# A change to a kernel

A Trainium2 kernel in raw Bass. Each change is traced through the code before it is run; then its result is given, and at the end why.

## The inputs

The reference program's inputs, by name, type and shape:

~~~text
L0_attn_x: float32 [32, 256, 128]
L0_attn_w_qkv: float32 [384, 128]
L0_attn_w_out: float32 [128, 128]
L0_attn_b_out: float32 [128]
L0_attn_random_features: float32 [64, 8]
L0_ffn_wqkv: float32 [2, 128, 1536]
L0_ffn_q_scale: float32 [2, 64]
L0_ffn_k_scale: float32 [2, 64]
L0_ffn_wo: float32 [2, 512, 128]
L0_ffn_ln_g: float32 [2, 128]
L0_ffn_ln_b: float32 [2, 128]
L0_ffn_w1: float32 [2, 128, 682]
L0_ffn_b1: float32 [2, 682]
L0_ffn_w2: float32 [2, 341, 128]
L0_ffn_b2: float32 [2, 128]
~~~

## The kernel

This version passes the check below. Parts that the changes do not touch are left out, as marked.

~~~python
from contextlib import ExitStack
import numpy as np
import concourse.bass as bass
from concourse import mybir
F32 = mybir.dt.float32
BF16 = mybir.dt.bfloat16
ALU = mybir.AluOpType
ACT = mybir.ActivationFunctionType
AX = mybir.AxisListType
P = 128
TPB = 2
ROWS = 257
HEADS_A, DIM_A, FEAT = 16, 8, 64
GH = 8
HEADS, DH, WIN = 8, 64, 64
UH = 4
EPS_LN, EPS_A = 1e-5, 1e-6
MASKED = -2.0 ** 100
# ... lines 19 to 32 left out
def window_masks():
# ... lines 34 to 36 left out
    before = np.where(i > j, MASKED, 0.0)
    odd = np.concatenate([before, own], 1)
    even = np.concatenate([own, before], 1)
    first = np.concatenate([own, np.full((WIN, WIN), MASKED)], 1)
    both = [np.concatenate([first, odd], 0), np.concatenate([even, odd], 0)]
# ... lines 42 to 49 left out
def build(nc, x, w_qkv, w_out, b_out, rf, wqkv, q_scale, k_scale, wo, ln_g, ln_b, w1, b1, w2, b2, out,
          upto=5):
    B, N, D = x.shape
    assert N == TPB * P and D == P
    L, _, QKV = wqkv.shape
    INNER = QKV // 3
# ... lines 56 to 65 left out
    with ExitStack() as ctx:
        def sb(name, shape, dt=F32):
            return ctx.enter_context(nc.sbuf_tensor(name, shape, dt))
        def sem(name):
            return ctx.enter_context(nc.semaphore(name))
        x1_d = nc.dram_tensor("x1_d", [B, N, D], F32, kind="Internal").ap()
        y_d = [nc.dram_tensor(f"y{n}_d", [B, ROWS, D], F32, kind="Internal").ap() for n in range(2 * L)]
        ident = sb("ident", [P, P])
# ... lines 74 to 87 left out
        wo_s = sb("wo_s", [P, L, INNER // P, D])
# ... lines 89 to 97 left out
        bank = [pairs[n // 2][:, 512 * (n % 2):512 * (n % 2) + 512] for n in range(8)]
# ... lines 99 to 107 left out
        def load(eng, dst, src):
            eng.dma_start(dst, src).then_inc(w_in, 16)
            n_w[0] += 16
        block = ctx.enter_context(nc.Block())
        def setup_sync(sp):
# ... lines 113 to 141 left out
            for n in range(2 * L):
                sp.dma_start(y_d[n][:, 0, :], zrow[:, :]).then_inc(zero_out, 16)
        def setup_gpsimd(pool):
            nc.gpsimd.memset(ident[:], 0.0).then_inc(set_c, 1)
# ... lines 146 to 149 left out
        def setup_vector(dve):
# ... lines 151 to 153 left out
            nc.vector.tensor_copy(ident_b[:], ident[:]).then_inc(set_done, 1)
# ... lines 155 to 167 left out
            nc.vector.memset(vt[:], 1.0).then_inc(set_done, 1)
            nc.vector.memset(ve[:], 1.0).then_inc(set_done, 1)
        N_SET = 1 + 4 * L + 4 + 4
        def setup_tensor(pe):
            pe.wait_ge(set_c, 2)
            pe.wait_ge(w_in, n_w[0])
            for c in range(4):
                nc.tensor.transpose(bank[c][:, 0:P], wq_raw[:, c, :], ident[:]).then_inc(set_ps, 1)
        def setup_done(eng):
            eng.wait_ge(set_done, N_SET)
            eng.wait_ge(set_c, 3)
            eng.wait_ge(w_in, n_w[0])
# ... lines 180 to 212 left out
        FT = 2 * TPB
        f_h = sb("f_h", [P, 2, FT, D])
        f_y = sb("f_y", [P, 2, FT, D])
        f_x1 = sb("f_x1", [P, 2, FT, D])
# ... lines 217 to 233 left out
        yt = sb("yt", [P, 2, TPB, D])
        hT = sb("hT", [P, N])
# ... lines 236 to 245 left out
        qrot = sb("qrot", [P, TPB, INNER])
        krot = sb("krot", [P, TPB, INNER])
        qT = sb("qT", [P, TPB, 4, P])
        kT = sb("kT", [P, 4, TPB, P])
        vt = sb("vt", [P, 2, TPB, HEADS, DH + 1])
        ve = sb("ve", [P, 2, HEADS, DH + 1])
        mx = sb("mx", [P, 2, UH])
        nb = sb("nb", [P, 2, UH])
        pr = sb("pr", [P, 2, UH, P])
        pT = sb("pT", [P, 2, UH, P])
# ... lines 256 to 266 stand in the diff
        def until(eng, s, v):
            if isinstance(v, int) and v <= 0:
                return
            eng.wait_ge(s, v)
        def apart(eng):
            eng.sem_inc(passed, 1)
        def inv_std(pool, ve, rs, mv, stats_ready, v, ve_sem, rs_sem):
            until(pool, stats_ready, v)
            apart(pool)
            nc.gpsimd.tensor_scalar(ve, mv, EPS_LN, None, ALU.add).then_inc(ve_sem, 1)
            pool.wait_ge(ve_sem, v)
            nc.gpsimd.tensor_tensor(rs, ve, half_neg[:, 0:ve.shape[-1]], ALU.pow).then_inc(rs_sem, 1)
        def stats(dve, src, st, mv, tiles, st_sem, v, mv_sem):
            for t in range(tiles):
                nc.vector.bn_stats(st[:, t, :], src[:, t, :]).then_inc(st_sem, 1)
# ... lines 282 to 299 left out
        def par_of(i, odd):
            return i % 2 if isinstance(i, int) else int(odd)
        def a_sync(sp, i, ahead, now, behind, odd=True):
# ... lines 303 to 318 left out
        def a_pool(pool, i, ahead, now, behind, odd=True):
# ... lines 320 to 322 left out
            if behind:
                n = i - 1
                inv_std(pool, a_ve2[:], a_rs2[:], a_mv2[:, :, 1], A["mv2"], n + 1, A["ve2"], A["rs2"])
                pool.wait_ge(A["yn"], n + 1)
                pool.wait_ge(A[f"xr_in{1 - p}"], 16 * half_count(n))
                until(pool, A[f"out{1 - p}"], 32 * (half_count(n) - 1))
                nc.gpsimd.tensor_tensor(a_x1[:, 1 - p], a_y2[:], xr[:, 1 - p], ALU.add).then_inc(A["x1"], 1)
                inv_std(pool, a_ve3[:], a_rs3[:], a_mv3[:, :, 1], A["mv3"], n + 1, A["ve3"], A["rs3"])
        def a_act(act, i, ahead, now, behind, odd=True):
# ... lines 332 to 339 left out
            if now:
                act.wait_ge(A["xT_ps"], i + 1)
                nc.scalar.copy(a_xT[:], bank[6][:, 0:N]).then_inc(A["xT"], 1)
# ... lines 343 to 363 left out
            if behind:
                act.wait_ge(A["oT_ps"], n + 1)
                nc.scalar.copy(a_oT[:], bank[6][:, 0:N]).then_inc(A["oT"], 1)
# ... lines 367 to 371 left out
        def a_pe(pe, i, ahead, now, behind, odd=True):
# ... lines 373 to 426 left out
            if behind:
# ... lines 428 to 433 left out
                m.then_inc(A["o_ps"], 1)
                pe.wait_ge(A["o"], n + 1)
                pe.wait_ge(A["v"], i + 1 if now else i)
                for t in range(TPB):
                    m = nc.tensor.transpose(bank[6][:, t * P:(t + 1) * P], a_o[:, t, :], ident[:])
                m.then_inc(A["oT_ps"], 1)
                pe.wait_ge(A["oT"], n + 1)
# ... lines 441 to 443 left out
                m.then_inc(A["w_ps"], 1)
# ... lines 445 to 450 left out
        def a_dve(dve, i, ahead, now, behind, odd=True):
            p = par_of(i, odd)
            n = i - 1
            if ahead:
                dve.wait_ge(A[f"x_in{1 - p}"], 16 * half_count(i + 1))
# ... lines 456 to 465 left out
            if ahead:
                dve.wait_ge(A["rs"], i + 2)
# ... lines 468 to 473 left out
                dve.sem_inc(A["xn"], 1)
            if behind:
                o = bank[7][:, 160:448].rearrange("p (h c) -> p h c", c=9)
                rd = a_rd[:].rearrange("p t h -> p (t h)")
                dve.wait_ge(A["o_ps"], n + 1)
                nc.vector.tensor_scalar(rd, o[:, :, 8], EPS_A, None, ALU.add).then_inc(A["rd"], 1)
# ... lines 480 to 486 left out
                dve.wait_ge(A["w_ps"], n + 1)
                nc.vector.tensor_tensor(a_y[:], bank[6][:, N:2 * N].rearrange("p (t d) -> p t d", d=D),
                                        bout[:].unsqueeze(1).broadcast_to([P, TPB, D]), ALU.add).then_inc(A["y"], 1)
# ... lines 490 to 495 left out
                j.then_inc(A["yn"], 1)
# ... lines 497 to 499 left out
                until(dve, A[f"out{1 - p}"], 32 * (half_count(n) - 1))
                for t in range(TPB):
                    j = normal(a_yo[:, 1 - p], a_x1[:, 1 - p], a_mv3, a_rs3, t)
                j.then_inc(A["yo"], 1)
# ... lines 504 to 510 stand in the diff
                until(sp, T["hT_ps"], 2 * (n - 1))
                for c, row in ((0, 1), (1, 0)):
                    sp.dma_start(hs[:, p, :, 64 * c:64 * c + 64],
                                 y_d[2 * l][bass.ds(i, 1), row:row + N, 64 * c:64 * c + 64].rearrange(
                                     "b (t p) d -> p (b t) d", p=P)).then_inc(T[f"h_in{p}"], 16)
            if behind:
                b = i - 1
                n = l * B + b
# ... lines 519 to 531 stand in the diff
                for t in range(TPB):
                    pool.wait_ge(T["ss"], 2 * n + t + 1)
                    apart(pool)
                    nc.gpsimd.tensor_scalar(ss[:, p, t, :], ss[:, p, t, :], 1e-24, None, ALU.max
                                            ).then_inc(T["ssm"], 1)
                    pool.wait_ge(T["ssm"], 2 * n + t + 1)
# ... lines 538 to 541 left out
                    rotary(nc.gpsimd, pool, qraw[:, t, :], m1q, m2q, qrot[:, t, :], l, 0, t, T["qm"],
                           2 * (2 * n + t + 1), T["qT_ps"], 2 * (n - 1) + t + 1 if not isinstance(n, int) or n else 0,
                           T["qrot"])
        def rotary(on, eng, src, m1, m2, dst, l, a, t, m_sem, m_count, read_sem, read_count, done):
# ... lines 546 to 551 left out
                sin = ltab[:, l, a + 1, t, 32 * c:32 * c + 32].unsqueeze(1).broadcast_to([P, HEADS, DH // 2])
                on.tensor_tensor(d4[:, :, c, :], s4[:, :, 1 - c, :], sin, ALU.mult).then_inc(m_sem, 1)
# ... lines 554 to 560 stand in the diff
            def exps(u):
                act.wait_ge(T["nb"], 4 * n + u + 1)
                until(act, T["pT_ps"], 4 * n + u - 1)
                for j in range(UH):
                    h = 2 * j + u % 2
                    e = nc.scalar.activation(pr[:, u % 2, j, :], bank[u % 2][:, j * P:(j + 1) * P], ACT.Exp,
                                             bias=nb[:, u % 2, j:j + 1], scale=rr[:, 1 - p, u // 2, h:h + 1])
                e.then_inc(T["p"], 1)
            def qk_in(t):
                act.wait_ge(T["q_ps"], 2 * n1 + t + 1)
                until(act, T["qrot"], 2 * (n1 - 1) + t + 1 if not isinstance(n1, int) or n1 else 0)
                nc.scalar.copy(qraw[:, t, :], bank[6 + t][:])
                until(act, T["ss"], 2 * n1 + t)
                nc.scalar.activation(sq[:, 0:INNER], bank[6 + t][:], ACT.Square).then_inc(T["q"], 1)
                act.wait_ge(T["k_ps"], 2 * n1 + t + 1)
                until(act, T["kn"], 2 * (n1 - 1) + t + 1 if not isinstance(n1, int) or n1 else 0)
                nc.scalar.copy(kraw[:, t, :], bank[7 - t][:])
                nc.scalar.activation(sq[:, INNER:], bank[7 - t][:], ACT.Square).then_inc(T["k"], 1)
            def v_in(t):
                act.wait_ge(T["v_ps"], 2 * n1 + t + 1)
                until(act, T["o_ps"], 4 * (n1 - 1))
                v = bank[6 + t][:].rearrange("p (h d) -> p h d", d=DH)
# ... lines 583 to 625 stand in the diff
            def peak(u):
                dve.wait_ge(T["s_ps"], 4 * n + u + 1)
# ... lines 628 to 632 left out
                                               in1=rr[:, 1 - p, u // 2, u % 2:HEADS:2], op0=ALU.mult, op1=ALU.mult
                                               ).then_inc(T["nb"], 1)
# ... lines 635 to 647 stand in the diff
            def squares(t):
                dve.wait_ge(T["k"], 2 * n1 + t + 1)
                nc.vector.tensor_reduce(ss[:, p, t, :], sq[:].rearrange("p (h d) -> p h d", d=DH), AX.X, ALU.add
                                        ).then_inc(T["ss"], 1)
            def keys(t):
                dve.wait_ge(T["rr"], 2 * n1 + t + 1)
                until(dve, T["krot"], 2 * n1 + t)
                nc.vector.tensor_tensor(kn[:].rearrange("p (h d) -> p h d", d=DH),
                                        kraw[:, t, :].rearrange("p (h d) -> p h d", d=DH),
                                        rr[:, p, t, HEADS:].unsqueeze(2).broadcast_to([P, HEADS, DH]), ALU.mult
                                        ).then_inc(T["kn"], 1)
# ... lines 659 to 701 stand in the diff
            def turn(src, t, b, into):
                for j in range(4):
                    m = nc.tensor.transpose(bank[b][:, j * P:(j + 1) * P], src[:, t, j * P:(j + 1) * P], ident[:])
                m.then_inc(into, 1)
            def project(t):
                pe.wait_ge(T["hT"], 2 * n1 + t + 1)
                if t == 0:
                    until(pe, T["k"], 2 * n1)
                else:
                    pe.wait_ge(T["k"], 2 * n1 + 1)
                nc.tensor.matmul(bank[6 + t][:], hT[:, t * P:(t + 1) * P], wqkv_s[:, l, 0:INNER],
                                 start=True, stop=True).then_inc(T["q_ps"], 1)
                until(pe, T["v"], 2 * n1 + t)
                nc.tensor.matmul(bank[7 - t][:], hT[:, t * P:(t + 1) * P], wqkv_s[:, l, INNER:2 * INNER],
                                 start=True, stop=True).then_inc(T["k_ps"], 1)
                pe.wait_ge(T["q"], 2 * n1 + t + 1)
                nc.tensor.matmul(bank[6 + t][:], hT[:, t * P:(t + 1) * P], wqkv_s[:, l, 2 * INNER:],
                                 start=True, stop=True).then_inc(T["v_ps"], 1)
            def scores(u):
                t, b = u // 2, bank[u % 2]
                pe.wait_ge(T["qT"], 2 * n + t + 1)
                pe.wait_ge(T["kT"], 2 * n + t + 1)
                until(pe, T["p"], 4 * n + u - 1)
                nc.tensor.matmul(b[:], ident_b[:], masks[:, t, :], start=True, stop=False, skip_group_check=True)
                for j in range(UH):
                    r, c = 64 * (u % 2), j
                    own = kT[r:r + 64, c, 1 - t, :]
                    for w in range(2):
                        q = qT[r:r + 64, t, c, 64 * w:64 * w + 64]
# ... lines 731 to 733 left out
                        elif t == 0:
                            nc.tensor.matmul(o[:, 0:64], q, own[:, 0:64], start=False, stop=True,
                                             skip_group_check=True)
                        else:
                            both = kT[r:r + 64, c, :, :].rearrange("p t (w k) -> p (t w) k", k=64)[:, 0:4:3, :]
                            nc.tensor.matmul(o, q, both, start=False, stop=True, skip_group_check=True)
# ... lines 740 to 851 stand in the diff
                for c, row in ((0, 1), (1, 0)):
                    sp.dma_start(f_h[:, p, tt, 64 * c:64 * c + 64],
                                 y_d[2 * l + 1][bass.ds(b, 1), row:row + N, 64 * c:64 * c + 64].rearrange(
                                     "b (t p) d -> p (b t) d", p=P)).then_inc(G[f"in{p}"], 16)
                sp.dma_start(f_y[:, p, tt, :], y_d[2 * l + 1][bass.ds(b, 1), 1:ROWS, :].rearrange(
                    "b (t p) d -> p (b t) d", p=P)).then_inc(G[f"in{p}"], 16)
                if l == L - 1:
                    sp.dma_start(f_x1[:, p, tt, :], x1_d[bass.ds(b, 1)].rearrange("b (t p) d -> p (b t) d", p=P)
                                 ).then_inc(G[f"in{p}"], 16)
        def f_in_count(l, i):
            return 96 * (M // 2 * l) + (96 if l < L - 1 else 128) * half_count(i)
        def f_store(sp, l, i, odd=False):
            p = par_of(i, odd)
            m = l * M + i
            src, ready = (f_o, "o") if l == L - 1 else (f_yn, "yn")
            until(sp, G[ready], i + 1 if l == L - 1 else m + 1)
            for k in range(2):
                tt = slice(TPB * k, TPB * k + TPB)
                if l == L - 1:
                    dst = out[bass.ds(2 * i + k, 1)]
                else:
                    dst = y_d[2 * l + 2][bass.ds(2 * i + k, 1), 1:ROWS, :]
                sp.dma_start(dst.rearrange("b (t p) d -> p (b t) d", p=P), src[:, p, tt, :]
                             ).then_inc(G[f"out{p}"], 16)
        def f_pool(pool, l, i, odd=False):
            p = par_of(i, odd)
            m = l * M + i
            inv_std(pool, f_ve[:], f_rs[:], f_mv[:, :, 1], G["mv"], m + 1, G["ve"], G["rs"])
            until(pool, G["yn"], m - 1)
            nc.gpsimd.tensor_tensor(f_yb[:, p], f_y[:, p], b2_s[:, l, :].unsqueeze(1).broadcast_to([P, FT, D]),
                                    ALU.add).then_inc(G["yb"], 1)
        def f_pool_end(pool, l, i, odd=False):
            if l == L - 1:
                p = par_of(i, odd)
                inv_std(pool, f_ve2[:], f_rs2[:], f_mv2[:, :, 1], G["mv2"], i + 1, G["ve2"], G["rs2"])
                pool.wait_ge(G["ln"], i + 1)
                until(pool, G[f"out{p}"], 32 * (M // 2 * l) + 32 * (half_count(i) - 1))
                nc.gpsimd.tensor_tensor(f_o[:, p], f_ln[:], f_x1[:, p], ALU.add).then_inc(G["o"], 1)
        def f_act(act, l, i, odd=False):
            m = l * M + i
            for c in range(HC):
                w = HW[c]
                act.wait_ge(G["g_ps"], HC * m + c + 1)
                until(act, G["u"], HC * m + c - 1)
                nc.scalar.activation(f_g[0:w, c % 2, :], bank[2 + c % 2][0:w, :], ACT.Gelu,
                                     bias=b1_s[0:w, l, 1, c:c + 1]).then_inc(G["g"], 1)
        def f_dve_in(dve, l, i, odd=False):
            p = par_of(i, odd)
            m = l * M + i
            dve.wait_ge(G[f"in{p}"], f_in_count(l, i))
            until(dve, G["rs"], m)
            stats(dve, f_h[:, p], f_st, f_mv, FT, G["st"], FT * (m + 1), G["mv"])
            dve.wait_ge(G["rs"], m + 1)
            until(dve, G["hT_ps"], m)
            for t in range(FT):
                j = normal(f_xn, f_h[:, p], f_mv, f_rs, t)
            j.then_inc(G["xn"], 1)
        def f_dve_turned(dve, l, i, odd=False):
            p = par_of(i, odd)
            m = l * M + i
            dve.wait_ge(G["hT_ps"], m + 1)
            until(dve, G["a_ps"], HC * (m - 1))
            nc.vector.tensor_scalar(f_hT[:, p, :], bank[0][:], lngb[:, l, 0:1], lngb[:, l, 1:2], ALU.mult, ALU.add
                                    ).then_inc(G["hT"], 1)
        def f_dve_gate(dve, l, i, odd=False):
            p = par_of(i, odd)
            m = l * M + i
            until(dve, G["w_ps"], m - 1)
            for c in range(HC):
                w = HW[c]
                dve.wait_ge(G["g"], HC * m + c + 1)
                dve.wait_ge(G["a_ps"], HC * m + c + 1)
                nc.vector.scalar_tensor_tensor(out=f_u[0:w, p, c, :], in0=bank[4 + c % 2][0:w, :],
                                               scalar=b1_s[0:w, l, 0, c:c + 1], in1=f_g[0:w, c % 2, :],
                                               op0=ALU.add, op1=ALU.mult).then_inc(G["u"], 1)
        def f_dve_out(dve, l, i, odd=False):
            p = par_of(i, odd)
            m = l * M + i
            dve.wait_ge(G["yb"], m + 1)
            dve.wait_ge(G["w_ps"], m + 1)
# ... lines 932 to 935 left out
            nc.vector.tensor_tensor(f_yn[:, p].rearrange("p t d -> p (t d)"), f_yb[:, p].rearrange("p t d -> p (t d)"),
                                    bank[6 + p][:], ALU.add).then_inc(G["yn"], 1)
            if l == L - 1:
                dve.wait_ge(G["yn"], m + 1)
# ... lines 940 to 946 left out
        def f_pe_turn(pe, l, i, odd=False):
            m = l * M + i
            pe.wait_ge(G["xn"], m + 1)
            until(pe, G["hT"], m)
            for t in range(FT):
                j = nc.tensor.transpose(bank[0][:, t * P:(t + 1) * P], f_xn[:, t, :], ident[:])
            j.then_inc(G["hT_ps"], 1)
        def f_pe_up(pe, l, i, odd=False):
            p = par_of(i, odd)
            m = l * M + i
            pe.wait_ge(G["hT"], m + 1)
            for c in range(HC):
                w = HW[c]
                k = HC * m + c
                until(pe, G["g"], k - 1 if c else k)
                nc.tensor.matmul(bank[2 + c % 2][0:w, :], w1_s[:, l, HID + c * P:HID + c * P + w], f_hT[:, p, :],
                                 start=True, stop=True).then_inc(G["g_ps"], 1)
                until(pe, G["u"], k - 1 if c else k)
                nc.tensor.matmul(bank[4 + c % 2][0:w, :], w1_s[:, l, c * P:c * P + w], f_hT[:, p, :],
                                 start=True, stop=True).then_inc(G["a_ps"], 1)
        def f_pe_down(pe, l, i, odd=False):
            p = par_of(i, odd)
            m = l * M + i
            pe.wait_ge(G["u"], HC * (m + 1))
            until(pe, G["yn"], m - 1)
            for t in range(FT):
                for c in range(HC):
# ... lines 974 to 987 stand in the diff
        def _(sp):
            setup_sync(sp)
            steps(sp, lambda *a, **k: a_sync(sp, *a, **k))
            for p in range(2):
                sp.wait_ge(A[f"out{p}"], 16 * B)
            sp.wait_ge(zero_out, 16 * 2 * L)
# ... lines 994 to 1012 stand in the diff
        @block.gpsimd
        def _(pool):
            setup_gpsimd(pool)
            setup_done(pool)
            steps(pool, lambda *a, **k: a_pool(pool, *a, **k))
            for l in range(L):
# ... lines 1019 to 1029 stand in the diff
            steps(act, lambda *a, **k: a_act(act, *a, **k))
            for l in range(L):
# ... lines 1032 to 1039 stand in the diff
            setup_done(dve)
            steps(dve, lambda *a, **k: a_dve(dve, *a, **k))
            for l in range(L):
# ... lines 1043 to 1057 stand in the diff
            setup_done(pe)
            steps(pe, lambda *a, **k: a_pe(pe, *a, **k))
            for l in range(L):
# ... lines 1061 to 1072 stand in the diff
def kernel(**inputs):
    import numpy as _np
    import concourse.bacc as _bacc
# ... lines 1076 to 1088 left out
~~~

## The check

Each version is built for the chip and then run in the instruction-level simulator with its race detector on. The run must end, and the outputs must be finite and agree with the reference within bounds. A version can fail by a data race, a semaphore race, a deadlock, NaN or inf, wrong values, a read of memory that it has not written, or a refusal by the build. The simulator fills memory that was never written with NaN and refuses most reads of bytes that still belong to an earlier tile.

## Change 1, to the kernel above

~~~diff
--- before.py
+++ after.py
@@ -256,11 +256,11 @@
         rl = sb("rl", [P, 2, UH])
         ot = sb("ot", [P, TPB, INNER])
         oT = sb("oT", [P, TPB, 4, P])
-        yn = sb("yn", [P, TPB, D])
+        yn = sb("yn", [P, 2, TPB, D])
         T = {k: sem("T_" + k) for k in (
             "h_in0", "h_in1", "y_in0", "y_in1", "hT_ps", "hT", "q_ps", "k_ps", "v_ps", "q", "k", "v", "ss", "rr",
             "kn", "km", "krot", "qm", "qrot", "qT_ps", "qT", "kT_ps", "kT", "s_ps", "mx", "nb", "p", "pT_ps", "pTa",
-            "pTb", "o_ps", "rl", "o", "oT_ps", "oT", "w_ps", "yn", "out", "ssm")}
+            "pTb", "o_ps", "rl", "o", "oT_ps", "oT", "w_ps", "yn", "out0", "out1", "ssm")}
         G = {k: sem("F_" + k) for k in (
             "in0", "in1", "st", "mv", "ve", "rs", "xn", "hT_ps", "hT", "g_ps", "a_ps", "g", "u", "yb", "w_ps", "yn",
             "st2", "mv2", "ve2", "rs2", "ln", "o", "out0", "out1")}
@@ -504,7 +504,7 @@
         def half_count(n):
             return n // 2 + 1
         MASK_FIRST = True
-        def t_sync(sp, l, i, now, behind, odd=True):
+        def t_sync(sp, l, i, now, behind, tail, odd=True):
             p = par_of(i, odd)
             if now:
                 n = l * B + i
@@ -519,13 +519,13 @@
                 until(sp, T["yn"], 2 * (n - 1))
                 sp.dma_start(yt[:, 1 - p], y_d[2 * l][bass.ds(b, 1), 1:ROWS, :].rearrange(
                     "b (t p) d -> p (b t) d", p=P)).then_inc(T[f"y_in{1 - p}"], 16)
-        def t_store(sp, l, i, odd=True):
-            b = i - 1
-            n = l * B + b
-            sp.wait_ge(T["yn"], 2 * (n + 1))
-            sp.dma_start(y_d[2 * l + 1][bass.ds(b, 1), 1:ROWS, :].rearrange("b (t p) d -> p (b t) d", p=P), yn[:]
-                         ).then_inc(T["out"], 16)
-        def t_pool(pool, l, i, now, behind, odd=True):
+            if tail:
+                b = i - 2
+                n = l * B + b
+                sp.wait_ge(T["yn"], 2 * (n + 1))
+                sp.dma_start(y_d[2 * l + 1][bass.ds(b, 1), 1:ROWS, :].rearrange("b (t p) d -> p (b t) d", p=P),
+                             yn[:, p]).then_inc(T[f"out{p}"], 16)
+        def t_pool(pool, l, i, now, behind, tail, odd=True):
             p = par_of(i, odd)
             if now:
                 n = l * B + i
@@ -554,7 +554,7 @@
             eng.wait_ge(m_sem, m_count)
             until(eng, read_sem, read_count)
             on.tensor_tensor(dst, m1[:], m2[:], ALU.add).then_inc(done, 1)
-        def t_act(act, l, i, now, behind, odd=True):
+        def t_act(act, l, i, now, behind, tail, odd=True):
             p = par_of(i, odd)
             n1 = l * B + i
             n = n1 - 1
@@ -583,43 +583,44 @@
                 nc.scalar.copy(vt[:, p, t, :, 0:DH], v)
                 r = 64 * (1 - t)
                 nc.scalar.copy(ve[r:r + 64, p, :, 0:DH], v[r:r + 64]).then_inc(T["v"], 1)
-            if behind:
-                for t in range(TPB):
-                    act.wait_ge(T["qT_ps"], 2 * n + t + 1)
-                    nc.scalar.copy(qT[:, t].rearrange("p j n -> p (j n)"), bank[2][:]).then_inc(T["qT"], 1)
+            def turned_q(t):
+                act.wait_ge(T["qT_ps"], 2 * n + t + 1)
+                nc.scalar.copy(qT[:, t].rearrange("p j n -> p (j n)"), bank[2][:]).then_inc(T["qT"], 1)
+            def turned_p(u):
+                act.wait_ge(T["pT_ps"], 4 * n + u + 1)
+                until(act, T["o_ps"], 4 * n + u - 1)
+                nc.scalar.copy(pT[:, 1].rearrange("p j n -> p (j n)"), bank[3][:]).then_inc(T["pTb"], 1)
+            def turned_o(k, t):
+                act.wait_ge(T["oT_ps"], 2 * k + t + 1)
+                nc.scalar.copy(oT[:, t].rearrange("p j n -> p (j n)"), bank[2][:]).then_inc(T["oT"], 1)
             if now:
                 for t in range(TPB):
                     act.wait_ge(T["hT_ps"], 2 * n1 + t + 1)
                     until(act, T["v_ps"], 2 * n1 - 1 + t)
                     nc.scalar.copy(hT[:, t * P:(t + 1) * P], bank[2 + t][:, 0:P]).then_inc(T["hT"], 1)
             if behind:
+                turned_q(0)
+            if now:
+                qk_in(0)
+                v_in(0)
+            if tail:
+                turned_o(n - 1, 1)
+            if behind:
                 exps(0)
-            if now:
-                qk_in(0)
-            if behind:
                 exps(1)
-            if now:
-                v_in(0)
+                turned_q(1)
+            if now:
+                qk_in(1)
+            if behind:
+                turned_p(1)
+            if now:
+                v_in(1)
             if behind:
                 exps(2)
-                act.wait_ge(T["pT_ps"], 4 * n + 2)
-                until(act, T["o_ps"], 4 * n)
-                nc.scalar.copy(pT[:, 1].rearrange("p j n -> p (j n)"), bank[3][:]).then_inc(T["pTb"], 1)
-            if now:
-                qk_in(1)
-            if behind:
+                turned_o(n, 0)
                 exps(3)
-            if now:
-                v_in(1)
-            if behind:
-                act.wait_ge(T["oT_ps"], 2 * n + 1)
-                nc.scalar.copy(oT[:, 0].rearrange("p j n -> p (j n)"), bank[3][:]).then_inc(T["oT"], 1)
-                act.wait_ge(T["pT_ps"], 4 * n + 4)
-                act.wait_ge(T["o_ps"], 4 * n + 2)
-                nc.scalar.copy(pT[:, 1].rearrange("p j n -> p (j n)"), bank[2][:]).then_inc(T["pTb"], 1)
-                act.wait_ge(T["oT_ps"], 2 * n + 2)
-                nc.scalar.copy(oT[:, 1].rearrange("p j n -> p (j n)"), bank[2][:]).then_inc(T["oT"], 1)
-        def t_dve(dve, l, i, now, behind, odd=True):
+                turned_p(3)
+        def t_dve(dve, l, i, now, behind, tail, odd=True):
             p = par_of(i, odd)
             n1 = l * B + i
             n = n1 - 1
@@ -635,13 +636,14 @@
             def turned(u):
                 dve.wait_ge(T["pT_ps"], 4 * n + u + 1)
                 until(dve, T["o_ps"], 4 * n + u - 1)
-                nc.vector.tensor_copy(pT[:, 0].rearrange("p j n -> p (j n)"), bank[2][:]).then_inc(T["pTa"], 1)
-            def divide(u):
+                nc.vector.tensor_copy(pT[:, 0].rearrange("p j n -> p (j n)"), bank[2 + u // 2][:]
+                                      ).then_inc(T["pTa"], 1)
+            def divide(k, u):
                 o = bank[4 + u % 2][:, 0:UH * (DH + 1)].rearrange("p (j d) -> p j d", d=DH + 1)
-                dve.wait_ge(T["o_ps"], 4 * n + u + 1)
+                dve.wait_ge(T["o_ps"], 4 * k + u + 1)
                 nc.vector.reciprocal(rl[:, u % 2, :], o[:, :, DH]).then_inc(T["rl"], 1)
-                dve.wait_ge(T["rl"], 4 * n + u + 1)
-                until(dve, T["oT_ps"], 2 * (n - 1) + u // 2 + 1)
+                dve.wait_ge(T["rl"], 4 * k + u + 1)
+                until(dve, T["oT_ps"], 2 * (k - 1) + u // 2 + 1)
                 nc.vector.tensor_tensor(ot[:, u // 2].rearrange("p (j c d) -> p j c d", c=2, d=DH)[:, :, u % 2, :],
                                         o[:, :, 0:DH], rl[:, u % 2, :].unsqueeze(2).broadcast_to([P, UH, DH]),
                                         ALU.mult).then_inc(T["o"], 1)
@@ -659,43 +661,46 @@
                 dve.wait_ge(T["kn"], 2 * n1 + t + 1)
                 rotary(nc.vector, dve, kn[:], m1k, m2k, krot[:, t, :], l, 2, t, T["km"], 2 * (2 * n1 + t + 1),
                        T["kT_ps"], 2 * (n1 - 1) + t + 1 if not isinstance(n1, int) or n1 else 0, T["krot"])
-            def residual(t):
+            def residual(k, t, q):
                 if t == 0:
-                    dve.wait_ge(T[f"y_in{1 - p}"], 16 * half_count(n))
-                    until(dve, T["out"], 16 * n)
-                dve.wait_ge(T["w_ps"], 2 * n + t + 1)
-                nc.vector.tensor_tensor(yn[:, t, :], yt[:, 1 - p, t, :], bank[3][:, 0:D], ALU.add
+                    dve.wait_ge(T[f"y_in{q}"], 16 * half_count(k))
+                    until(dve, T[f"out{q}"], 16 * (half_count(k) - 1))
+                dve.wait_ge(T["w_ps"], 2 * k + t + 1)
+                nc.vector.tensor_tensor(yn[:, q, t, :], yt[:, q, t, :], bank[2 + t][:, 0:D], ALU.add
                                         ).then_inc(T["yn"], 1)
-            if behind:
-                for t in range(TPB):
-                    dve.wait_ge(T["kT_ps"], 2 * n + t + 1)
-                    nc.vector.tensor_copy(kT[:, :, 1 - t, :], bank[3][:].rearrange("p (j n) -> p j n", n=P)
-                                          ).then_inc(T["kT"], 1)
+            def turned_k(t):
+                dve.wait_ge(T["kT_ps"], 2 * n + t + 1)
+                nc.vector.tensor_copy(kT[:, :, 1 - t, :], bank[3][:].rearrange("p (j n) -> p j n", n=P)
+                                      ).then_inc(T["kT"], 1)
+            if tail:
+                divide(n - 1, 3)
+            if behind:
+                turned_k(0)
                 peak(0)
+            if tail:
+                residual(n - 1, 1, p)
+            if now:
+                squares(0)
+            if behind:
                 peak(1)
+                turned_k(1)
                 turned(0)
             if now:
-                squares(0)
+                keys(0)
+            if behind:
+                divide(n, 0)
+            if now:
+                squares(1)
             if behind:
                 peak(2)
-            if now:
-                keys(0)
-            if behind:
-                divide(0)
+                divide(n, 1)
                 peak(3)
                 turned(2)
-                divide(1)
-            if now:
-                squares(1)
-            if behind:
-                divide(2)
-                residual(0)
+                residual(n, 0, 1 - p)
+                divide(n, 2)
             if now:
                 keys(1)
-            if behind:
-                divide(3)
-                residual(1)
-        def t_pe(pe, l, i, now, behind, odd=True):
+        def t_pe(pe, l, i, now, behind, tail, odd=True):
             p = par_of(i, odd)
             n1 = l * B + i
             n = n1 - 1
@@ -740,112 +745,131 @@
                 m.then_inc(T["s_ps"], 1)
             def turn_p(u):
                 pe.wait_ge(T["p"], 4 * n + u + 1)
-                b = (2, 3, 2, 2)[u]
                 if u == 0:
-                    pe.wait_ge(T["hT"], 2 * n1 + 1 if now else 2 * n1)
+                    pe.wait_ge(T["qT"], 2 * n + 2)
                 elif u == 1:
-                    pe.wait_ge(T["hT"], 2 * n1 + 2 if now else 2 * n1)
+                    pe.wait_ge(T["kT"], 2 * n + 2)
                 elif u == 2:
-                    pe.wait_ge(T["pTa"], 2 * n + 1)
+                    pe.wait_ge(T["pTb"], 2 * n + 1)
                 else:
                     pe.wait_ge(T["pTa"], 2 * n + 2)
                 for j in range(UH):
-                    m = nc.tensor.transpose(bank[b][:, j * P:(j + 1) * P], pr[:, u % 2, j, :], ident[:])
+                    m = nc.tensor.transpose(bank[2 + (u > 0)][:, j * P:(j + 1) * P], pr[:, u % 2, j, :], ident[:])
                 m.then_inc(T["pT_ps"], 1)
-            def weigh(u):
+            def weigh(k, u, q):
                 t, b = u // 2, bank[4 + u % 2]
-                pe.wait_ge(T["pTb" if u % 2 else "pTa"], 2 * n + u // 2 + 1)
-                pe.wait_ge(T["v"], 2 * n + 2)
-                until(pe, T["o"], 4 * n + u - 1)
+                pe.wait_ge(T["pTb" if u % 2 else "pTa"], 2 * k + u // 2 + 1)
+                pe.wait_ge(T["v"], 2 * k + 2)
+                until(pe, T["o"], 4 * k + u - 1)
                 apart(pe)
                 for j in range(UH):
                     h = 2 * j + u % 2
                     o = b[:, j * (DH + 1):(j + 1) * (DH + 1)]
                     if t == 0:
-                        nc.tensor.matmul(o[0:64], pT[0:64, u % 2, j, 0:64], vt[0:64, 1 - p, 0, h, :],
+                        nc.tensor.matmul(o[0:64], pT[0:64, u % 2, j, 0:64], vt[0:64, q, 0, h, :],
                                          start=True, stop=True)
                     else:
-                        nc.tensor.matmul(o[0:64], pT[:, u % 2, j, 0:64], ve[:, 1 - p, h, :], start=True, stop=True)
-                    m = nc.tensor.matmul(o[64:128], pT[:, u % 2, j, 64:128], vt[:, 1 - p, t, h, :],
+                        nc.tensor.matmul(o[0:64], pT[:, u % 2, j, 0:64], ve[:, q, h, :], start=True, stop=True)
+                    m = nc.tensor.matmul(o[64:128], pT[:, u % 2, j, 64:128], vt[:, q, t, h, :],
                                          start=True, stop=True)
                 m.then_inc(T["o_ps"], 1)
-            def turn_o(t):
-                pe.wait_ge(T["o"], 4 * n + 2 * t + 2)
+            def turn_o(k, t):
+                pe.wait_ge(T["o"], 4 * k + 2 * t + 2)
                 if t == 0:
-                    pe.wait_ge(T["pTb"], 2 * n + 1)
+                    pe.wait_ge(T["pTa"], 2 * k + 1)
+                elif behind:
+                    pe.wait_ge(T["qT"], 2 * n + 1)
                 else:
-                    pe.wait_ge(T["pTb"], 2 * n + 2)
-                turn(ot, t, 3 - t, T["oT_ps"])
-            def out_project(t):
-                pe.wait_ge(T["oT"], 2 * n + t + 1)
+                    pe.wait_ge(T["yn"], 2 * k + 1)
+                turn(ot, t, 2, T["oT_ps"])
+            def out_project(k, t):
+                pe.wait_ge(T["oT"], 2 * k + t + 1)
                 if t == 1:
-                    pe.wait_ge(T["yn"], 2 * n + 1)
+                    if behind:
+                        pe.wait_ge(T["kT"], 2 * n + 1)
+                    else:
+                        pe.wait_ge(T["pTb"], 2 * k + 2)
                 for c in range(4):
-                    m = nc.tensor.matmul(bank[3][:, 0:D], oT[:, t, c, :], wo_s[:, l, c, :],
+                    m = nc.tensor.matmul(bank[2 + t][:, 0:D], oT[:, t, c, :], wo_s[:, l, c, :],
                                          start=(c == 0), stop=(c == 3))
                 m.then_inc(T["w_ps"], 1)
-            if behind:
-                for t in range(TPB):
-                    pe.wait_ge(T["qrot"], 2 * n + t + 1)
-                    if t == 0:
-                        until(pe, T["oT"], 2 * n)
-                    else:
-                        pe.wait_ge(T["qT"], 2 * n + 1)
-                    turn(qrot, t, 2, T["qT_ps"])
-                    pe.wait_ge(T["krot"], 2 * n + t + 1)
-                    if t == 0:
-                        until(pe, T["yn"], 2 * n)
-                    else:
-                        pe.wait_ge(T["kT"], 2 * n + 1)
-                    turn(krot, t, 3, T["kT_ps"])
+            def turn_qk(t):
+                pe.wait_ge(T["qrot"], 2 * n + t + 1)
+                if t == 0 and now:
+                    pe.wait_ge(T["hT"], 2 * n1 + 2)
+                elif t == 0:
+                    pe.wait_ge(T["yn"], 2 * n - 1)
+                    pe.wait_ge(T["pTb"], 2 * n)
+                elif tail:
+                    pe.wait_ge(T["yn"], 2 * n)
+                else:
+                    pe.wait_ge(T["qT"], 2 * n + 1)
+                    pe.wait_ge(T["kT"], 2 * n + 1)
+                turn(qrot, t, 2, T["qT_ps"])
+                pe.wait_ge(T["krot"], 2 * n + t + 1)
+                turn(krot, t, 3, T["kT_ps"])
             if now:
                 pe.wait_ge(T[f"h_in{p}"], 32 * half_count(n1))
-                for t in range(TPB):
-                    if t == 0:
-                        until(pe, T["qT"], 2 * n1)
-                    else:
-                        until(pe, T["kT"], 2 * n1)
+                if behind:
+                    until(pe, T["yn"], 2 * n - 1)
+                    until(pe, T["pTb"], 2 * n)
+                else:
+                    until(pe, T["yn"], 2 * n1)
+                for t in range(TPB):
                     nc.tensor.transpose(bank[2 + t][:, 0:P], hs[:, p, t, :], ident[:]).then_inc(T["hT_ps"], 1)
+            if tail:
+                weigh(n - 1, 3, p)
+            if behind:
+                turn_qk(0)
+            if now:
+                project(0)
+            if tail:
+                turn_o(n - 1, 1)
             if behind:
                 scores(0)
-            if now:
-                project(0)
+            if tail:
+                out_project(n - 1, 1)
             if behind:
                 scores(1)
+                turn_qk(1)
+            if now:
+                project(1)
+            if behind:
                 turn_p(0)
+                turn_p(1)
+                weigh(n, 0, 1 - p)
                 scores(2)
-                turn_p(1)
-                weigh(0)
-            if now:
-                project(1)
-            if behind:
+                weigh(n, 1, 1 - p)
+                turn_o(n, 0)
                 scores(3)
                 turn_p(2)
-                weigh(1)
-                turn_o(0)
+                out_project(n, 0)
+                weigh(n, 2, 1 - p)
                 turn_p(3)
-                weigh(2)
-                out_project(0)
-                weigh(3)
-                turn_o(1)
-                out_project(1)
         def t_steps(eng, step):
-            step(0, True, False)
-            step(1, True, True)
-            step(2, True, True)
+            step(0, True, False, False)
+            step(1, True, True, False)
+            step(2, True, True, True)
             with eng.Fori(3, B - 2, 2) as i:
-                step(i, True, True)
-                step(i + 1, True, True, odd=False)
-            step(B - 1, True, True)
-            step(B, False, True)
+                step(i, True, True, True)
+                step(i + 1, True, True, True, odd=False)
+            step(B - 1, True, True, True)
+            step(B, False, True, True)
+            step(B + 1, False, False, True)
         M = B // 2
         def f_sync(sp, l, i, odd=False, load_next=True):
             p = par_of(i, odd)
             m = l * M + i
             until(sp, G["xn"], 1 * (m - 1))
+            if not isinstance(m, int):
+                apart(sp)
             until(sp, G["yb"], 1 * (m - 1))
             if l == L - 1:
+                if not isinstance(m, int):
+                    apart(sp)
                 until(sp, G["o"], i - 1)
+            if not isinstance(m, int):
+                apart(sp)
             for k in range(2):
                 b = 2 * i + k
                 tt = slice(TPB * k, TPB * k + TPB)
@@ -974,14 +998,24 @@
                     j = nc.tensor.matmul(bank[6 + p][:, t * P:(t + 1) * P], f_u[0:HW[c], p, c, t * P:(t + 1) * P],
                                          w2_s[0:HW[c], l, c, :], start=(c == 0), stop=(c == HC - 1))
             j.then_inc(G["w_ps"], 1)
-        def in_loop(eng, first, body, last):
-            first()
-            body(1, True)
-            body(2, False)
-            with eng.Fori(3, M - 2, 2) as i:
-                body(i, True)
-                body(i + 1, False)
-            last()
+        def f_steps(eng, load, up, turn, down, normalise=None):
+            def step(i, odd):
+                def part(f, d):
+                    k = i + d
+                    if f and not (isinstance(k, int) and not 0 <= k < M):
+                        f(k, odd=odd ^ (d % 2 == 1))
+                part(load, 3)
+                part(up, 0)
+                part(turn, 1)
+                part(down, -1)
+                part(normalise, 2)
+            for i in range(-3, 3):
+                step(i, i % 2 == 1)
+            with eng.Fori(3, M - 4, 2) as i:
+                step(i, True)
+                step(i + 1, False)
+            for i in range(M - 3, M + 1):
+                step(i, i % 2 == 1)
         def phase(eng, k):
             eng.wait_ge(phase_end, k)
         @block.sync
@@ -994,19 +1028,12 @@
             sp.sem_inc(phase_end, 1)
             for l in range(L):
                 phase(sp, 2 * l + 1)
-                def t_step(i, now, behind, odd=True):
-                    t_sync(sp, l, i, now, behind, odd)
-                    if behind:
-                        t_store(sp, l, i, odd)
-                t_steps(sp, t_step)
-                sp.wait_ge(T["out"], 16 * B * (l + 1))
+                t_steps(sp, lambda *a, **k: t_sync(sp, l, *a, **k))
+                for p in range(2):
+                    sp.wait_ge(T[f"out{p}"], 8 * B * (l + 1))
                 sp.sem_inc(phase_end, 1)
                 phase(sp, 2 * l + 2)
-                def both(i, odd=False):
-                    f_sync(sp, l, i + 1, not odd)
-                    f_store(sp, l, i, odd)
-                in_loop(sp, lambda: (f_sync(sp, l, 0), f_sync(sp, l, 1), f_store(sp, l, 0)), both,
-                        lambda: f_store(sp, l, M - 1))
+                f_steps(sp, lambda i, **k: f_sync(sp, l, i, **k), None, None, lambda i, **k: f_store(sp, l, i, **k))
                 for p in range(2):
                     sp.wait_ge(G[f"out{p}"], 32 * (M // 2) * (l + 1))
                 sp.sem_inc(phase_end, 1)
@@ -1019,11 +1046,8 @@
                 phase(pool, 2 * l + 1)
                 t_steps(pool, lambda *a, **k: t_pool(pool, l, *a, **k))
                 phase(pool, 2 * l + 2)
-                def both(i, odd=False):
-                    f_pool(pool, l, i + 1, not odd)
-                    f_pool_end(pool, l, i, odd)
-                in_loop(pool, lambda: (f_pool(pool, l, 0), f_pool(pool, l, 1), f_pool_end(pool, l, 0)), both,
-                        lambda: f_pool_end(pool, l, M - 1))
+                f_steps(pool, None, None, None, lambda i, **k: f_pool_end(pool, l, i, **k),
+                        lambda i, **k: f_pool(pool, l, i, **k))
         @block.scalar
         def _(act):
             setup_done(act)
@@ -1032,8 +1056,7 @@
                 phase(act, 2 * l + 1)
                 t_steps(act, lambda *a, **k: t_act(act, l, *a, **k))
                 phase(act, 2 * l + 2)
-                in_loop(act, lambda: f_act(act, l, 0), lambda i, odd: f_act(act, l, i, odd),
-                        lambda: f_act(act, l, M - 1))
+                f_steps(act, None, lambda i, **k: f_act(act, l, i, **k), None, None)
         @block.vector
         def _(dve):
             setup_vector(dve)
@@ -1043,15 +1066,9 @@
                 phase(dve, 2 * l + 1)
                 t_steps(dve, lambda *a, **k: t_dve(dve, l, *a, **k))
                 phase(dve, 2 * l + 2)
-                def both(i, odd=False, ahead=True):
-                    if ahead:
-                        f_dve_in(dve, l, i + 1, not odd)
-                    f_dve_gate(dve, l, i, odd)
-                    if ahead:
-                        f_dve_turned(dve, l, i + 1, not odd)
-                    f_dve_out(dve, l, i, odd)
-                in_loop(dve, lambda: (f_dve_in(dve, l, 0), f_dve_turned(dve, l, 0), both(0)), both,
-                        lambda: both(M - 1, True, ahead=False))
+                f_steps(dve, None, lambda i, **k: f_dve_gate(dve, l, i, **k),
+                        lambda i, **k: f_dve_turned(dve, l, i, **k), lambda i, **k: f_dve_out(dve, l, i, **k),
+                        lambda i, **k: f_dve_in(dve, l, i, **k))
         @block.tensor
         def _(pe):
             setup_tensor(pe)
@@ -1061,12 +1078,8 @@
                 phase(pe, 2 * l + 1)
                 t_steps(pe, lambda *a, **k: t_pe(pe, l, *a, **k))
                 phase(pe, 2 * l + 2)
-                def both(i, odd=False, ahead=True):
-                    f_pe_up(pe, l, i, odd)
-                    if ahead:
-                        f_pe_turn(pe, l, i + 1, not odd)
-                    f_pe_down(pe, l, i, odd)
-                in_loop(pe, lambda: (f_pe_turn(pe, l, 0), both(0)), both, lambda: both(M - 1, True, ahead=False))
+                f_steps(pe, None, lambda i, **k: f_pe_up(pe, l, i, **k), lambda i, **k: f_pe_turn(pe, l, i, **k),
+                        lambda i, **k: f_pe_down(pe, l, i, **k))
 _INS = ["L0_attn_x", "L0_attn_w_qkv", "L0_attn_w_out", "L0_attn_b_out", "L0_attn_random_features", "L0_ffn_wqkv",
         "L0_ffn_q_scale", "L0_ffn_k_scale", "L0_ffn_wo", "L0_ffn_ln_g", "L0_ffn_ln_b", "L0_ffn_w1", "L0_ffn_b1",
         "L0_ffn_w2", "L0_ffn_b2"]
~~~

### Trace

1. Hunks in order.
 - Buffers: `yn` gains two slots; semaphore `out` splits into `out0`/`out1`.
 - `t_sync`: takes `tail` and absorbs the store, `b = i - 2`, from `yn[:, p]`.
 - `t_act`: copies become `turned_q/p/o`, reordered; `turned_o` reads bank 2 and `turned_p` bank 3.
 - `t_dve`: `turned` reads `bank[2 + u // 2]`; `divide(k, u)` and `residual(k, t, q)`; the last divide and residual move to the tail.
 - `t_pe`: `weigh(k,3)`, `turn_o(k,1)`, `out_project(k,1)` move one step later; new waits on banks 2 and 3.
 - `t_steps`: adds step `B + 1`.
 - `f_sync`: `apart` calls added.
 - `in_loop` becomes `f_steps`, with load at i+3, up at i, turn at i+1, down at i-1, normalise at i+2, for all five engines.

2. Bank 2 in a middle attention step (n behind, n-1 tail). PE writes in order: hT, qrot t=0, `turn_o(n-1,1)`, qrot t=1, `turn_p(0)`, `turn_o(n,0)`, `out_project(n,0)`. The guards are `yn` 2n-1 (residual(n-1,0)), `hT` 2n1+2, `qT` 2n+1, `oT` 2n (waited in `out_project(n-1,1)`), `qT` 2n+2, `pTa` 2n+1, `oT` 2n+1. Each names the previous reader.

3. Bank 3: hT, krot t=0, `out_project(n-1,1)`, krot t=1, `turn_p(1)`, `turn_p(2)`, `turn_p(3)`. The guards are `pTb` 2n, `hT` 2n1+2, `kT` 2n+1, `yn` 2n, `kT` 2n+2, `pTb` 2n+1, `pTa` 2n+2. All match. In step 1 `yn` -1 and `pTb` 0 are skipped when l=0, but `project(1)` of step 0 already waited `hT` 2 on the same PE queue, so the copies are over.

4. Could the new attention order cycle? DVE starts with `divide(n-1,3)`, which needs `weigh(n-1,3)`, needing only `pTb` 2n and `o` 4n-2 from the previous step. `turn_o(n-1,1)` then needs `o` 4n and `qT` 2n+1, and ACT reaches `turned_q(0)` before `turned_o(n-1,1)`. `out_project(n-1,1)` feeds residual(n-1,1), which releases `turn_qk(1)` through `yn` 2n; DVE reaches that residual before `turned_k(1)`. `qk_in(1)` waits `ss` 2n1+1, given by `squares(0)`, ahead of `peak(1)`. `turn_p(1)` needs `kT` 2n+2, which DVE gives before `turned(0)`. No cycle appears on the printed lines.

5. Slots. `v_in` for n1 overwrites `vt[:, p]` of item n-1 and waits `o_ps` 4(n1-1) = 4n, the count after `weigh(n-1,3)`. For `yn`, item n uses slot 1-p and waits `out{1-p}` >= 16·(n//2), all earlier stores of that parity. The final store at i = B+1 is item B-1 with p = 1, its own parity. These hold.

6. `f_steps` indices: straight steps -3..2, a loop covering 3..M-4, then M-3..M. Inside the loop the largest load is (M-4)+3 = M-1, in range. The parity `odd ^ (d % 2 == 1)` is right for d = -1, since -1 % 2 is 1. M is `B // 2`; for an even M of at least 8 no item is skipped.

7. `f_pool(i+2)` waits `yn` m-1 = i+1, which `f_dve_out(i)` gives only in DVE step i+1. Does that block? In `f_pool`, `inv_std` comes before that wait, so `rs` for item i+2 is given and `f_dve_in(i+2)` finishes. DVE proceeds to `f_dve_out(i)`, whose `yb` came from an earlier Pool step. It closes.

8. Loads run three ahead with two slots. `f_sync` of item m waits `xn` m-1 and `yb` m-1. At step i the load of i+3 needs `xn` and `yb` of item i+1, which are normalised in step i-1. These two waits are reachable.

9. In the last layer there is a third wait: `until(sp, G["o"], i - 1)`. `G["o"]` rises only in `f_pool_end`, passed as `down`, d = -1. Is item m-2's `o` reachable before item m is needed? By hand for `l == L - 1`:
 - SP: step -3 loads item 0, step -2 item 1, step -1 item 2 with `until(sp, G["o"], 1)`. It needs `f_pool_end(0)`.
 - Pool: step -2 `f_pool(0)`, step -1 `f_pool(1)`, step 0 `f_pool(2)`; `f_pool_end(0)` comes in step 1. `f_pool(2)` starts with `inv_std`, waiting `G["mv"]` m+1 for item 2.
 - DVE: step -2 `f_dve_in(0)`; step -1 `f_dve_turned(0)`, `f_dve_in(1)`; step 0 `f_dve_gate(0)`, `f_dve_turned(1)`, `f_dve_in(2)`. The last waits `G["in0"]` at `f_in_count(l, 2)`, 128 more than item 0's count, and only item 2's eight DMAs can supply that. `f_dve_out(0)` is in DVE step 1.

10. The ring is: SP withholds item 2's loads until `o` = 1; Pool cannot reach `f_pool_end(0)` because `f_pool(2)` wants item 2's `mv`; DVE cannot give that `mv`, nor reach `f_dve_out(0)`, because `f_dve_in(2)` wants item 2's loads. Could another increment free it? `G["o"]` has one incrementer, and `until` skips only integers <= 0, while item 2 gives 1. Could DVE run past its wait? The Trainium skill's PSUM page describes the VectorE queue as strict FIFO, and the wait stands in front of `bn_stats` in program order. The ring stands.

11. Earlier layers skip the `o` wait, so their F phases can run. In the removed order the load of i+1 stood beside `f_pool_end(i)` and asked only for item i-1's `o`, so the same wait was satisfiable there.

12. The added `apart` calls only increment `passed`; the line that creates that semaphore is left out, and the ring does not depend on it.

13. Weighing: the attention phase closes on the printed waits. The last layer's F phase stops at item 2 on every schedule, whatever the timing, with SP, Pool and DVE waiting on each other. The forecast is a deadlock.

Verdict before the run: it deadlocks (chance of passing: 3 in 100).

### Result

The version deadlocked.

~~~text
DeadlockException: Deadlock detected!
simulate(): machine quiescent with 10 timeline(s) still parked — deadlock:
  Core 0: DVE waits for SP, SP waits for PL, PL waits for DVE.
  The program has branches, so an instruction said to be still to come may never run.
  Core 0: DVE is stuck at I-4841 (EventSemaphore, just before kernel.py:281): F_in0 (Sem193) is 896 and must be >= 1024. SP I-612 (DMACopy, kernel.py:877) would add 16, but SP is stuck at it; 23 more instructions would add to it.
  Core 0: SP is stuck at I-612 (DMACopy, kernel.py:877): F_o (Sem214) is 0 and must be >= 1. PL I-1462 (TensorTensor, kernel.py:913) would add 1, but comes 8 instructions after I-1449, where PL is stuck; 7 more instructions would add to it.
  Core 0: PL is stuck at I-1449 (EventSemaphore, just before kernel.py:276): F_mv (Sem196) is 18 and must be >= 19. DVE I-4851 (BNStatsAggregate, kernel.py:285) would add 1, but comes 9 instructions after I-4841, where DVE is stuck; 5 more instructions would add to it.
  Core 0: PE is stuck at I-8464 (Matmult, kernel.py:989): F_u (Sem205) is 51 and must be >= 52. DVE I-4861 (TensorScalarPtr, kernel.py:948) would add 1, but comes 16 instructions after I-4841, where DVE is stuck; 20 more instructions would add to it.
  Core 0: ACT is stuck at I-2857 (Activation, kernel.py:920): F_u (Sem205) is 51 and must be >= 52. DVE I-4861 (TensorScalarPtr, kernel.py:948) would add 1, but comes 16 instructions after I-4841, where DVE is stuck; 20 more instructions would add to it.
~~~

## Trying a fix

Steps 9 and 10 found this ring. F_in0 at 896 of 1024 is DVE lacking item 2's loads, F_o at 0 of 1 holds SP before them, and F_mv at 18 of 19 holds Pool. Only f_x1 needs that wait, so its load must come later, counted separately.

~~~diff
--- before.py
+++ after.py
@@ -264,5 +264,5 @@
         G = {k: sem("F_" + k) for k in (
             "in0", "in1", "st", "mv", "ve", "rs", "xn", "hT_ps", "hT", "g_ps", "a_ps", "g", "u", "yb", "w_ps", "yn",
-            "st2", "mv2", "ve2", "rs2", "ln", "o", "out0", "out1")}
+            "st2", "mv2", "ve2", "rs2", "ln", "o", "out0", "out1", "x1_in0", "x1_in1")}
         def until(eng, s, v):
             if isinstance(v, int) and v <= 0:
@@ -865,8 +865,4 @@
                 apart(sp)
             until(sp, G["yb"], 1 * (m - 1))
-            if l == L - 1:
-                if not isinstance(m, int):
-                    apart(sp)
-                until(sp, G["o"], i - 1)
             if not isinstance(m, int):
                 apart(sp)
@@ -880,9 +876,17 @@
                 sp.dma_start(f_y[:, p, tt, :], y_d[2 * l + 1][bass.ds(b, 1), 1:ROWS, :].rearrange(
                     "b (t p) d -> p (b t) d", p=P)).then_inc(G[f"in{p}"], 16)
-                if l == L - 1:
+        def f_sync_x1(sp, l, i, odd=False):
+            if l == L - 1:
+                p = par_of(i, odd)
+                until(sp, G["o"], i - 1)
+                if not isinstance(i, int):
+                    apart(sp)
+                for k in range(2):
+                    b = 2 * i + k
+                    tt = slice(TPB * k, TPB * k + TPB)
                     sp.dma_start(f_x1[:, p, tt, :], x1_d[bass.ds(b, 1)].rearrange("b (t p) d -> p (b t) d", p=P)
-                                 ).then_inc(G[f"in{p}"], 16)
+                                 ).then_inc(G[f"x1_in{p}"], 16)
         def f_in_count(l, i):
-            return 96 * (M // 2 * l) + (96 if l < L - 1 else 128) * half_count(i)
+            return 96 * (M // 2 * l) + 96 * half_count(i)
         def f_store(sp, l, i, odd=False):
             p = par_of(i, odd)
@@ -910,4 +914,5 @@
                 inv_std(pool, f_ve2[:], f_rs2[:], f_mv2[:, :, 1], G["mv2"], i + 1, G["ve2"], G["rs2"])
                 pool.wait_ge(G["ln"], i + 1)
+                pool.wait_ge(G[f"x1_in{p}"], 32 * half_count(i))
                 until(pool, G[f"out{p}"], 32 * (M // 2 * l) + 32 * (half_count(i) - 1))
                 nc.gpsimd.tensor_tensor(f_o[:, p], f_ln[:], f_x1[:, p], ALU.add).then_inc(G["o"], 1)
@@ -1034,5 +1039,6 @@
                 sp.sem_inc(phase_end, 1)
                 phase(sp, 2 * l + 2)
-                f_steps(sp, lambda i, **k: f_sync(sp, l, i, **k), None, None, lambda i, **k: f_store(sp, l, i, **k))
+                f_steps(sp, lambda i, **k: f_sync(sp, l, i, **k), lambda i, **k: f_sync_x1(sp, l, i, **k), None,
+                        lambda i, **k: f_store(sp, l, i, **k))
                 for p in range(2):
                     sp.wait_ge(G[f"out{p}"], 32 * (M // 2) * (l + 1))
~~~

Item 2's six remaining input DMAs no longer ask for `o`, so DVE and Pool reach `f_pool_end(0)`. The `f_x1` load of item i runs in SP step i, after `o` i-1, which Pool gives in its step i-1. Pool waits 32 per item of a parity on its own semaphore, and each slot's next increments follow that wait. Two more semaphores, an extra loop wait and left-out DVE lines 940 to 946 are the risks; they look moderate. Chance of passing: 84 in 100.

The patched version passed the check.

The run confirms the cause and that the hunks suffice together; none was tested alone, and the patched version was not run on a chip. It cures the fault: the `f_x1` load still follows its slot's last reader, and Pool waits for its data. It gives up the three-step lead of that load alone, at two more semaphores. Passing `f_sync_x1` as `turn` would issue it a step earlier, still after the main loads (not run).

## Why change 1 failed

The rule is the code's own: in a ring of engines, each engine's wait stands, in its program order, before the increment that the next engine waits for, so no timing can open it. A load may therefore wait only for work that can finish without that load.

Before the change `in_loop` kept to this: it ran `f_pool_end(0)` right after `f_pool(1)`, ahead of `f_pool(2)`, so the `o` wait of item 2's load needed nothing of item 2. With `part(normalise, 2)` and `part(down, -1)` that order is reversed. The chip would hang too (not run).

The trace in hindsight. The forecast was right, by the real cause, which steps 9 and 10 laid out.

Step 4 is incomplete in "needing only `pTb` 2n and `o` 4n-2": `weigh(n-1, 3)` also waits for `T["v"]` at 2(n-1) + 2 = 2n, which ACT gave two steps earlier, so its conclusion stands.

Step 12 leaves open a left-out line about `passed`, on which the ring does not depend. Step 6 left M open; the message's counts fit l * M = 16. The patched version passed the whole check, so the reordered attention phase and the deeper F pipeline hold there once the `f_x1` load is taken out of `f_sync`.

To carry over. When loads are moved further ahead in a software pipeline, list every semaphore the load waits for and find the step in which each engine raises it; a slot-release wait tied to the pipeline's last stage can then stand before the work that leads to that stage.
